# A change to a kernel

A Trainium2 kernel in raw Bass. Each change is traced through the code before it is run; then its result is given, and at the end why.

## The inputs

From the reference program:

~~~python
kernel_name = 'mk_perceiver_d1_seqx_r4_abe5f5'
~~~

The reference program's inputs, by name, type and shape:

~~~text
x: float32 [1, 128, 256]
ctx_1024: float32 [1, 12544, 256]
L0_xattn_W_q: float32 [256, 256]
L0_xattn_b_q: float32 [256]
L0_xattn_W_k: float32 [256, 256]
L0_xattn_b_k: float32 [256]
L0_xattn_W_v: float32 [256, 256]
L0_xattn_b_v: float32 [256]
L0_xattn_W_o: float32 [256, 256]
L0_xattn_b_o: float32 [256]
L0_attn_w_q: float32 [1024, 256]
L0_attn_w_kv: float32 [128, 256]
L0_attn_w_out: float32 [256, 1024]
L0_attn_ln_g: float32 [256]
L0_attn_ln_b: float32 [256]
L0_attn_lno_g: float32 [256]
L0_attn_lno_b: float32 [256]
L0_ffn_Wqkv: float32 [6, 256, 3072]
L0_ffn_q_scale: float32 [6, 64]
L0_ffn_k_scale: float32 [6, 64]
L0_ffn_Wo: float32 [6, 1024, 256]
L0_ffn_ln_g: float32 [6, 256]
L0_ffn_ln_b: float32 [6, 256]
L0_ffn_W1: float32 [6, 256, 1364]
L0_ffn_b1: float32 [6, 1364]
L0_ffn_W2: float32 [6, 682, 256]
L0_ffn_b2: float32 [6, 256]
~~~

## The kernel

This version passes the check below. Parts that the changes do not touch are left out, as marked.

~~~python
from contextlib import ExitStack
import concourse.bass as bass
import numpy as np
from concourse import mybir
F32 = mybir.dt.float32
BF16 = mybir.dt.bfloat16
I32 = mybir.dt.int32
ALU = mybir.AluOpType
ACT = mybir.ActivationFunctionType
AX_X = mybir.AxisListType.X
P = 128
D = 256
DB = D // P
S = 12544
XH, XD = 16, 16
HT = P // XD
XS = float(XD) ** -0.5
C1 = 448
N1 = S // C1
C2 = 128
N2 = S // C2
UNIT = 2 * C2
NU = S // UNIT
GR = 32
NG = D // GR
COPIED = (0, 1, 3, 4, 6, 7)
DIRECT = (2, 5)
VW = XD + 1
H, HD = 16, 64
INNER = H * HD
HP = H // 2
FF = 682
FB = -(-FF // P)
FR = FF - (FB - 1) * P
DEPTH = 6
WINDOW = 64
MQA_SCALE = float(HD) ** -1.0
QK_SCALE = 8.0
EPS = 1e-5
MASKED = -1e30
NORM_FLOOR = 1e-12
NEWTON = 3
ROOT_STEPS = 1 + 3 * NEWTON
ROOT_GUESS = float(0x5F3759DF)
IDENT, SHIFT, HEADM, GROUPM, CAUSAL, BAND, COSQ, SINQ, COSK, SINK, CONSTS = np.cumsum(
    [0, P, P, HT, 2, P, P, HD, HD, HD, HD]).tolist()
BQ, BK, LNG, LNB, FG, FBIAS, B1A, B1G, COLS = np.cumsum(
    [0, DB, DB, DB, DB, DB * DEPTH, DB * DEPTH, FB * DEPTH, FB * DEPTH]).tolist()
BV, BO, LOG, LOB, B2, QSC, KSC, ROWS = np.cumsum(
    [0, D, D, D, D, D * DEPTH, HD * DEPTH, HD * DEPTH]).tolist()
ROW_FEATURE = np.arange(D).reshape(DB, P // GR, GR).transpose(0, 2, 1).reshape(D)
def constants():
# ... lines 53 to 56 left out
    feature = ROW_FEATURE[:P]
    t[:, HEADM:HEADM + HT] = feature[:, None] // XD == np.arange(HT)[None, :]
    t[:, GROUPM:GROUPM + 2] = feature[:, None] % GR // XD == np.arange(2)[None, :]
    q, k = i[:, None], i[None, :]
    t[:, CAUSAL:CAUSAL + P] = np.where(k > q, MASKED, 0.0)
    t[:, BAND:BAND + P] = np.where((k > q) | (q > k + WINDOW), MASKED, 0.0)
    half = np.arange(0, HD, 2, dtype=np.float32)
# ... lines 64 to 72 left out
def build(nc, x, ctxT, wqT, wkT, wvT, woT, aq, akv, ao, wqkv, wo, w1, w2, cols, rows, consts, out):
    with ExitStack() as ctx:
        def sb(name, shape, dt=F32):
            return ctx.enter_context(nc.sbuf_tensor(name, shape, dt))
        known = {}
        def sem(name):
            if name not in known:
                known[name] = ctx.enter_context(nc.semaphore(name))
            return known[name]
        ps = ctx.enter_context(nc.psum_tensor("ps", [P, 8, 512], F32))
        def banks(a, n, inner):
            return ps[:, a:a + n, :].rearrange("p b (g c) -> p (b g) c", c=inner)
        arena = sb("arena", [P, DB * S])
        keysT = arena[:].rearrange("p (t n) -> p t n", t=DB)
        place = [0]
        def view(n, c=None):
            v = arena[:, place[0]:place[0] + n]
            place[0] += n
            return v if c is None else v.rearrange("p (g c) -> p g c", c=c)
# ... lines 92 to 104 left out
        keys16 = sb("keys16", [P, 2, DB, C1], BF16)
        ctx1 = sb("ctx1", [P, 2, DB, C1])
        ctx2 = sb("ctx2", [P, 2, DB, UNIT])
        qstack = sb("qstack", [P, 2, NG, 2 * P], BF16)
        kstack = sb("kstack", [P, 2, NG, UNIT], BF16)
# ... lines 110 to 116 left out
        akv_s = sb("akv_s", [P, DB, 2 * HD])
        ao_s = sb("ao_s", [P, HP, D])
        colv = sb("colv", [P, COLS])
        rowv = sb("rowv", [P, ROWS])
# ... lines 121 to 152 left out
        kparts = ctx1[:].rearrange("p a b n -> p (a b n)").bitcast(BF16)[:, 0:2 * 3 * DB * UNIT].rearrange(
            "p (u s b n) -> p u s b n", u=2, s=3, b=DB)
# ... lines 155 to 158 left out
        qdiag = flatstack[:, 3 * DB * P:3 * DB * P + 3 * DB * 2 * P].rearrange("p (s b n) -> p s b n", s=3, b=DB)
# ... lines 160 to 165 left out
        gel = expd[:, 1, HP * P:HP * P + FB * P].rearrange("p (f q) -> p f q", q=P)
        wq_s, wk_s, wv_s, wxo_s = (wx[:, n] for n in range(4))
        ident = con[:, IDENT:IDENT + P]
        shiftm = con[:, SHIFT:SHIFT + P]
        def blocks(w):
            return w.rearrange("(b p) n -> p b n", p=P)
        ctx_v = blocks(ctxT)
        def bc(v, g, c):
            return v.unsqueeze(2).to_broadcast([P, g, c])
        def bg(v, g, c):
            return v.unsqueeze(1).to_broadcast([P, g, c])
        def wait(eng, name, n):
            if not isinstance(n, int) or n > 0:
                eng.wait_ge(sem(name), n)
        def stacked(block, half_of, dst):
            rows_r = dst[GR * block:GR * (block + 1)]
            return [(rows_r[:, t * NG // DB:(t + 1) * NG // DB, :], half_of[:, t, :]) for t in range(DB)]
        block = ctx.enter_context(nc.Block())
        @block.sync
        def _(sp):
            def load(dst, src, name):
                sp.dma_start(dst, src).then_inc(sem(name), 16)
            load(xt[:], x, "x_in")
            load(con[:], consts, "con_in")
            load(colv[:], cols, "col_in")
            load(wq_s, blocks(wqT), "wq_in")
            load(wk_s, blocks(wkT), "wk_in")
            for c in range(2):
                load(ctx1[:, c], ctx_v[:, :, c * C1:(c + 1) * C1], f"ctx1_in{c}")
            load(wv_s, blocks(wvT), "wv_in")
            load(rowv[:], rows.partition_broadcast(P), "row_in")
            load(wxo_s, blocks(woT), "wxo_in")
            load(akv_s[:], blocks(akv), "akv_in")
            sp.wait_ge(sem("queries_split"), 1)
            sp.wait_ge(sem("qstack_zero"), 1)
            for half, parts in enumerate(((0, 0, 0, 1), (2, 1, 1))):
                for blk, s in enumerate(parts):
                    for dst, src in (stacked(blk, qdiag[:, s], qstack[:, half])):
                        load(dst, src, "queries_stacked")
            load(ao_s[:], blocks(ao), "ao_in")
            def load_values(u, b):
                wait(sp, "values_projected", u * 2 - 2)
                load(ctx2[:, b], ctx_v[:, :, bass.ds(u * UNIT, UNIT)], f"ctx2_in{b}")
            load_values(0, 0)
            load_values(1, 1)
            with sp.Fori(1, N1 // 2) as i:
                for b in range(2):
                    sp.wait_ge(sem("key_tiles_projected"), i * 4 + 2 * (b - 1))
                    load(ctx1[:, b], ctx_v[:, :, bass.ds(i * (2 * C1) + b * C1, C1)], f"ctx1_in{b}")
            def stack_keys(u, b):
                sp.wait_ge(sem("part3_ready"), u + 1)
                wait(sp, "scores_ready", u * 4 - 4)
                for blk, s in enumerate((0, 1, 2, 0)):
                    for dst, src in (stacked(blk, kparts[:, b, s], kstack[:, b])):
                        load(dst, src, f"stacked{b}")
            stack_keys(0, 0)
            stack_keys(1, 1)
            with sp.Fori(1, NU // 2) as i:
                for b in range(2):
                    load_values(i * 2 + b, b)
                    stack_keys(i * 2 + b, b)
            load_values(NU - 1, 0)
            stack_keys(NU - 1, 0)
            def w2_loads(w2_i):
                load(w2_s[:, 0:FB - 1, :], w2_i[0:(FB - 1) * P, :].rearrange("(b p) n -> p b n", p=P), "w2_in")
                load(w2_s[0:FR, FB - 1, :], w2_i[(FB - 1) * P:FF, :], "w2_in")
            sp.wait_ge(sem("rest_ready"), NU)
            load(aq_s, blocks(aq), "aq_in")
            load(wqkv_s, blocks(wqkv[0]), "wqkv_in")
            load(wo_s, blocks(wo[0]), "wo_in")
            load(w1_s, blocks(w1[0]), "w1_in")
            w2_loads(w2[0])
            with sp.Fori(1, DEPTH) as i:
                sp.wait_ge(sem("v_projected"), i * 2)
                load(wqkv_s, blocks(wqkv[bass.ds(i, 1)].rearrange("a c n -> (a c) n")), "wqkv_in")
                sp.wait_ge(sem("attn_projected"), i + 1)
                load(wo_s, blocks(wo[bass.ds(i, 1)].rearrange("a c n -> (a c) n")), "wo_in")
                sp.wait_ge(sem("lin_projected"), i)
                load(w1_s, blocks(w1[bass.ds(i, 1)].rearrange("a c n -> (a c) n")), "w1_in")
                sp.wait_ge(sem("ffn_projected"), i)
                w2_loads(w2[bass.ds(i, 1)].rearrange("a c n -> (a c) n"))
            sp.wait_ge(sem("result"), 1)
            load(out, xn[:], "stored")
            sp.wait_ge(sem("stored"), 16)
        @block.gpsimd
        def _(pool):
            nc.gpsimd.memset(runmax, -3e38).then_inc(sem("runmax_set"), 1)
            nc.gpsimd.memset(qstack[:, 1, :, :], 0.0).then_inc(sem("qstack_zero"), 1)
            nc.gpsimd.memset(ones16[:], 1.0).then_inc(sem("ones_set"), 1)
            nc.gpsimd.memset(zeros[:], 0.0).then_inc(sem("zeros_set"), 1)
            nc.gpsimd.memset(vaug[:], 1.0).then_inc(sem("vaug_set"), 1)
            nc.gpsimd.memset(kT2[:], 0.0).then_inc(sem("mqa_keys_zero"), 1)
            nc.gpsimd.memset(warm[:, 0:1], 0.0).then_inc(sem("gelu_warm"), 1)
            nc.gpsimd.memset(warm[:, 1:2], 0.0).then_inc(sem("exp_warm"), 1)
            pool.wait_ge(sem("con_in"), 16)
            nc.gpsimd.tensor_copy(ident16[:], ident)
            for m, c0 in enumerate((CAUSAL, BAND)):
                for k in range(4):
                    last = nc.gpsimd.tensor_copy(masks16[:, m, k, :], con[:, c0:c0 + P])
            last.then_inc(sem("masks_ready"), 1)
            def split_keys(u, b):
                pool.wait_ge(sem("part1_ready"), u + 1)
                wait(pool, "part3_ready", u)
                nc.gpsimd.tensor_tensor(krest, keysT[:, :, bass.ds(u * UNIT, UNIT)], kparts[:, b, 0], ALU.subtract)\
                    .then_inc(sem("rest_ready"), 1)
                pool.wait_ge(sem("part2_ready"), u + 1)
                nc.gpsimd.tensor_tensor(kparts[:, b, 2], krest, kparts[:, b, 1], ALU.subtract)\
                    .then_inc(sem("part3_ready"), 1)
            split_keys(0, 0)
            split_keys(1, 1)
            with pool.Fori(1, NU // 2) as i:
                for b in range(2):
                    split_keys(i * 2 + b, b)
            split_keys(NU - 1, 0)
            pool.wait_ge(sem("scores_ready"), 2 * N2)
            nc.gpsimd.memset(kT_s[:], 0.0).then_inc(sem("keys_zero"), 1)
            pool.wait_ge(sem("row_in"), 16)
            pool.wait_ge(sem("col_in"), 16)
            def layer_vectors(i):
                G = nc.gpsimd
                G.tensor_copy(fcol[:, 0:2 * DB].rearrange("p (b g) -> p g b", g=2),
                              colv[:, FG:B1A].rearrange("p (g l b) -> p g l b", g=2, b=DB)[:, :, bass.ds(i, 1), :]
                              .rearrange("p g l b -> p g (l b)"))
                G.tensor_copy(fcol[:, 2 * DB:].rearrange("p (g f) -> p g f", g=2),
                              colv[:, B1A:COLS].rearrange("p (g l f) -> p g l f", g=2, f=FB)[:, :, bass.ds(i, 1), :]
                              .rearrange("p g l f -> p g (l f)"))
                half = HD // 2
                for n, (r0, c0, s0) in enumerate(((QSC, COSQ, SINQ), (KSC, COSK, SINK))):
                    G.tensor_tensor(rtab[:, 2 * n, :], con[:, c0:c0 + HD], rowv[:, bass.ds(i * HD + r0, HD)], ALU.mult)
                    G.tensor_tensor(rtab[:, 2 * n + 1, 0:half], con[:, s0:s0 + half],
                                    rowv[:, bass.ds(i * HD + (r0 + half), half)], ALU.mult)
                    last = G.tensor_tensor(rtab[:, 2 * n + 1, half:HD], con[:, s0 + half:s0 + HD],
                                           rowv[:, bass.ds(i * HD + r0, half)], ALU.mult)
                last.then_inc(sem("layer_vectors_ready"), 1)
            layer_vectors(0)
            with pool.Fori(1, DEPTH) as i:
                pool.wait_ge(sem("u_ready"), i)
                layer_vectors(i)
        @block.tensor
        def _(pe):
            mm = nc.tensor.matmul
            def project(dst, lhsT, rhs):
                for n, (a, b) in enumerate(zip(lhsT, rhs)):
                    last = mm(dst, a, b, start=n == 0, stop=n == len(lhsT) - 1)
                return last
            def transpose_blocks(dst, src, n=DB):
                for b in range(n):
                    last = nc.tensor.transpose(dst[:, b, :], src[:, b * P:(b + 1) * P], ident)
                return last
# ... lines 315 to 323 left out
            def project_piece(b, n):
                t, k = divmod(n, DB)
                last = mm(ps[:, t, 0:C1], wk_s[:, k, t * P:(t + 1) * P], ctx1[:, b, k, :],
                          start=k == 0, stop=k == DB - 1)
                if k == DB - 1:
                    last.then_inc(sem("key_tiles_projected"), 1)
            def rough_scores(c, b, arrived=None):
                pe.wait_ge(sem("keys_rounded"), c + 1)
                for hp in range(XH // 2):
                    if hp in COPIED:
                        a = COPIED.index(hp)
                        b0 = 4 + 2 * (a % 2)
                        wait(pe, "rough_copied", c * len(COPIED) + (a - 1))
                        done = "rough_for_copy"
                    else:
                        b0 = 2
                        wait(pe, "maxima_taken", c * len(DIRECT) + DIRECT.index(hp))
                        done = "rough_for_max"
                    for k in range(2):
                        t, j = divmod(2 * hp + k, HT)
                        last = mm(ps[:, b0 + k, 0:C1], qbd16[:, t, j, :], keys16[:, b, t, :], start=True, stop=True)
                    last.then_inc(sem(done), 1)
                    if arrived is not None and hp % 2 == 0:
                        if hp == 0:
                            pe.wait_ge(sem(f"ctx1_in{b}"), arrived)
                        if hp % 4 == 0:
                            pe.wait_ge(sem("key_tiles_kept"), c * 2 + (3 + hp // 4))
                        project_piece(b, hp // 2)
            pe.wait_ge(sem("wk_in"), 16)
            for b in range(2):
                pe.wait_ge(sem(f"ctx1_in{b}"), 16)
                for n in range(2 * DB):
                    if b and n % DB == 0:
                        pe.wait_ge(sem("key_tiles_kept"), n // DB + 1)
                    project_piece(b, n)
            pe.wait_ge(sem("queries_ready"), 1)
            rough_scores(0, 0, 32)
            rough_scores(1, 1, 32)
            with pe.Fori(1, N1 // 2 - 1) as i:
                rough_scores(i * 2, 0, i * 16 + 32)
                rough_scores(i * 2 + 1, 1, i * 16 + 32)
            rough_scores(N1 - 2, 0)
            rough_scores(N1 - 1, 1)
            pe.wait_ge(sem("ones_set"), 1)
            pe.wait_ge(sem("maxima_spread"), 1)
            for n in range(4):
                last = mm(ps[:, n, :], ones16[:], spread[:, 4 * n:4 * n + 4, :].rearrange("p a b -> p (a b)"),
                          start=True, stop=True)
            last.then_inc(sem("shift_summed"), 1)
            pe.wait_ge(sem("zeros_set"), 1)
            def scores(c, j, arrived):
                b, ub = j % 2, j // 2
                pe.wait_ge(sem(f"ctx2_in{ub}"), arrived * 16)
                wait(pe, "values_kept", c - 1)
                cs = slice(b * C2, (b + 1) * C2)
                project(ps[:, 5 + b, 0:D], [ctx2[:, ub, k, cs] for k in range(DB)],
                        [wv_s[:, k, :] for k in range(DB)]).then_inc(sem("values_projected"), 1)
                pe.wait_ge(sem(f"stacked{ub}"), arrived * (16 * 4 * DB))
                for t in range(DB):
                    wait(pe, "scores_shifted", c * 2 + (t - 1))
                    for g in range(4 * t, 4 * t + 4):
                        for part in range(2):
                            last = mm(ps[:, g // 2, (g % 2) * 2 * P:(g % 2 + 1) * 2 * P], kstack[:, ub, g, cs],
                                      qstack[:, part, g, :], start=part == 0, stop=part == 1)
                    last.then_inc(sem("scores_ready"), 1)
            def weigh(c, b, last_step=False):
                pe.wait_ge(sem("values_kept"), c + 1)
                for t in range(DB):
                    pe.wait_ge(sem("exps_ready"), c * 2 + (t + 1))
                    for h in range(t * HT, (t + 1) * HT):
                        g, j = divmod(h, 4)
                        last = mm(ps[32 * j:32 * j + VW, 4, g * P:(g + 1) * P], vaug[:, b, h, :],
                                  expd[:, b, h * P:(h + 1) * P], start=False,
                                  stop=last_step, skip_group_check=True)
                last.then_inc(sem("step_weighed"), 1)
            pe.wait_ge(sem("wv_in"), 16)
            pe.wait_ge(sem("shift_ready"), 1)
            mm(ps[:, 4, :], zeros[:], shift[:, 0:512], start=True, stop=False,
               skip_group_check=True)
            pe.wait_ge(sem("queries_stacked"), 16 * 7 * DB)
            for c in range(4):
                scores(c, c, 1)
# ... lines 406 to 419 left out
            pe.wait_ge(sem("xnatT_ready"), 1)
            pe.wait_ge(sem("wxo_in"), 16)
            project(ps[:, 2, 0:D], [xT[:, b, :] for b in range(DB)],
                    [wxo_s[:, b, :] for b in range(DB)]).then_inc(sem("xattn_projected"), 1)
            def attention(n4, n, w, mask, qT, kT, v):
                for b in range(4):
# ... lines 426 to 454 left out
            pe.wait_ge(sem("aq_in"), 16)
            pe.wait_ge(sem("akv_in"), 16)
            xTb = [xT[:, b, :] for b in range(DB)]
            for r in (0, HD):
# ... lines 459 to 465 left out
            pe.wait_ge(sem("mqa_q_ready"), 1)
            pe.wait_ge(sem("ao_in"), 16)
            pe.wait_ge(sem("masks_ready"), 1)
            attention(0, 1, ao_s, 0, lambda k: qT_s[:, k, :], lambda k: kT2[:], lambda h: vmq[:])
            with pe.Fori(0, DEPTH) as i:
# ... lines 471 to 494 left out
                pe.wait_ge(sem("z_ready"), i * 2 + 2)
                mm(ps[:, 7, 0:P], shiftm, zt[:, P:2 * P], start=True, stop=True).then_inc(sem("z_shifted"), 1)
                pe.wait_ge(sem("f_normed"), i + 1)
                transpose_blocks(banks(0, 1, P), xn2).then_inc(sem("f_turned"), 1)
# ... lines 499 to 502 left out
                        m = P if f < FB - 1 else FR
                        c0 = g * FF + f * P
                        last = project(banks(b0, 2, P)[0:m, f, :], [w1_s[:, b, c0:c0 + m] for b in range(DB)], xTb)
                    last.then_inc(sem(name), 1)
                pe.wait_ge(sem("w2_in"), i * 32 + 32)
                pe.wait_ge(sem("u_ready"), i + 1)
                rowsof = [P] * (FB - 1) + [FR]
                project(ps[:, 5, 0:D], [uT[0:m, f, :] for f, m in enumerate(rowsof)],
                        [w2_s[0:m, f, :] for f, m in enumerate(rowsof)]).then_inc(sem("ffn_projected"), 1)
        @block.scalar
        def _(act):
            def copy(dst, src):
                return nc.scalar.activation(dst, src, ACT.Copy)
            act.wait_ge(sem("xq_turned"), 1)
            copy(xT[:], banks(7, 1, P)[:, 0:DB, :]).then_inc(sem("xqT_ready"), 1)
            def keep_tile(c, t):
                act.wait_ge(sem("key_tiles_projected"), c * 2 + (t + 1))
                nc.scalar.activation(keysT[:, t, bass.ds(c * C1, C1)], ps[:, t, 0:C1], ACT.Identity,
                                     bias=colv[:, BK + t:BK + t + 1]).then_inc(sem("key_tiles_kept"), 1)
            def copy_rough(c, next_two=True, next_one=True):
                for a in range(len(COPIED)):
                    n = c * len(COPIED) + a
                    act.wait_ge(sem("rough_for_copy"), n + 1)
                    wait(act, "maxima_merged", n - 1)
                    copy(copied[:, a % 2].rearrange("p (k n) -> p k n", k=2),
                         ps[:, 4 + 2 * (a % 2):6 + 2 * (a % 2), 0:C1]).then_inc(sem("rough_copied"), 1)
                    if a == 0 and next_one:
                        keep_tile(c + 1, 1)
                    if a == 3 and next_two:
                        keep_tile(c + 2, 0)
            act.wait_ge(sem("col_in"), 16)
            keep_tile(0, 0)
            keep_tile(0, 1)
            keep_tile(1, 0)
            copy_rough(0)
            copy_rough(1)
            with act.Fori(1, N1 // 2 - 1) as i:
                for b in range(2):
                    copy_rough(i * 2 + b)
            copy_rough(N1 - 2, False)
            copy_rough(N1 - 1, False, False)
            def first_part(u, b):
                wait(act, f"stacked{b}", (u - b) * (8 * 4 * DB))
                copy(kparts[:, b, 0], keysT[:, :, bass.ds(u * UNIT, UNIT)]).then_inc(sem("part1_ready"), 1)
            def second_part(u, b):
                act.wait_ge(sem("rest_ready"), u + 1)
                copy(kparts[:, b, 1], krest).then_inc(sem("part2_ready"), 1)
            for u in range(2):
                first_part(u, u)
                second_part(u, u)
            act.wait_ge(sem("shift_summed"), 1)
            copy(shift[:], ps[:, 0:4, :].rearrange("p a b -> p (a b)")).then_inc(sem("shift_ready"), 1)
            def exps(c, b, t):
                act.wait_ge(sem("scores_shifted"), c * 2 + (t + 1))
                half = expd[:, b, t * HT * P:(t + 1) * HT * P]
                nc.scalar.activation(half, half, ACT.Exp, scale=XS).then_inc(sem("exps_ready"), 1)
            def unit(u, b, ahead=True):
                exps(u * 2, 0, 0)
                if ahead:
                    first_part(u + 2, b)
                exps(u * 2, 0, 1)
                exps(u * 2 + 1, 1, 0)
                if ahead:
                    second_part(u + 2, b)
                exps(u * 2 + 1, 1, 1)
            with act.Fori(0, NU // 2 - 1) as i:
                for b in range(2):
                    unit(i * 2 + b, b)
            unit(NU - 3, 0)
            unit(NU - 2, 1, False)
            unit(NU - 1, 0, False)
            act.wait_ge(sem("step_weighed"), N2)
            copy(oT_s, ps[:, 4, :]).then_inc(sem("xout_kept"), 1)
            act.wait_ge(sem("xnat_turned"), 1)
            copy(xT[:], banks(1, 1, P)[:, 0:DB, :]).then_inc(sem("xnatT_ready"), 1)
            def attention(n4, n):
                for h in range(H):
                    if h % 4 == 0:
                        act.wait_ge(sem("bias_ready"), n4 + (h // 4 + 1))
                    last = nc.scalar.activation(probs[:, h, :], banks(4, 4, P)[:, h, :], ACT.Exp,
                                                scale=expscale[:, h:h + 1], bias=expbias[:, h:h + 1],
                                                accum_out=ssum[:, h:h + 1])
                    if h % 4 == 3:
                        last.then_inc(sem("sim_exp"), 1)
            def turned(n4, n):
                for b in (0, 2):
                    act.wait_ge(sem("probs_turned"), n4 + (b + 1))
                    copy(probsT[:, 4 * b:4 * b + 4, :], banks(b, 1, P)).then_inc(sem("probsT_even"), 1)
                act.wait_ge(sem("weighed"), n * 2 - 1)
                copy(outT[:, 0:4, :], banks(4, 1, P)).then_inc(sem("outT_lo"), 1)
            act.wait_ge(sem("xa_turned"), 1)
            for b in range(DB):
                last = nc.scalar.activation(xT[:, b, :], ps[:, 7, b * P:(b + 1) * P], ACT.Identity,
                                            scale=colv[:, LNG + b:LNG + b + 1], bias=colv[:, LNB + b:LNB + b + 1])
            last.then_inc(sem("xaT_ready"), 1)
            act.wait_ge(sem("mqa_q_projected"), 1)
            copy(qT_s, banks(0, 2, P)).then_inc(sem("mqa_q_ready"), 1)
            attention(0, 1)
            turned(0, 1)
            with act.Fori(0, DEPTH) as i:
                act.wait_ge(sem("z_turned"), i + 1)
                copy(xT[:], banks(0, 1, P)[:, 0:DB, :]).then_inc(sem("zT_ready"), 1)
                for name, n in (("k", 1), ("q", 0), ("v", 2)):
                    for k in range(2):
                        act.wait_ge(sem(f"{name}_projected"), i * 2 + (k + 1))
                        h0 = n * H + k * HP
                        copy(qkv_s[:, h0:h0 + HP, :], banks(2 + 2 * n + k, 1, HD)).then_inc(sem(f"{name}_half_kept"), 1)
                    if name == "v":
                        break
                    act.wait_ge(sem(f"{name}_half_kept"), i * 2 + 2)
                    nc.scalar.activation(squares[:, n * H:(n + 1) * H, :], qkv_s[:, n * H:(n + 1) * H, :], ACT.Square)\
                        .then_inc(sem(f"{name}_squared"), 1)
                act.wait_ge(sem("k_turned"), i + 1)
                copy(kT_s[0:HD, :, 0:P], banks(0, 2, P)[0:HD]).then_inc(sem("kT_lo"), 1)
                act.wait_ge(sem("q_turned"), i + 1)
                copy(qT_s, banks(2, 2, P)).then_inc(sem("qT_ready"), 1)
                attention(i * 4 + 4, i + 2)
                act.wait_ge(sem("gelu_warm"), i + 1)
                nc.scalar.activation(warm[:, 0:1], con[:, IDENT:IDENT + 1], ACT.Gelu).then_inc(sem("gelu_warm"), 1)
                turned(i * 4 + 4, i + 2)
                act.wait_ge(sem("f_turned"), i + 1)
                for b in range(DB):
                    last = nc.scalar.activation(xT[:, b, :], ps[:, 0, b * P:(b + 1) * P], ACT.Identity,
                                                scale=fcol[:, 2 * b:2 * b + 1], bias=fcol[:, 2 * b + 1:2 * b + 2])
                last.then_inc(sem("fT_ready"), 1)
                act.wait_ge(sem("gate_projected"), i + 1)
                for f in range(FB):
                    m = P if f < FB - 1 else FR
                    nc.scalar.activation(gel[0:m, f, :], banks(3, 2, P)[0:m, f, :], ACT.Gelu,
                                         bias=fcol[0:m, 2 * DB + FB + f:2 * DB + FB + f + 1])\
                        .then_inc(sem("gelu_ready"), 1)
                act.wait_ge(sem("exp_warm"), i + 1)
                nc.scalar.activation(warm[:, 1:2], con[:, IDENT:IDENT + 1], ACT.Exp).then_inc(sem("exp_warm"), 1)
        @block.vector
        def _(dve):
            V = nc.vector
            def link(ins, name, n=1):
                ins.then_inc(sem(name), 1)
                dve.wait_ge(sem(name), n)
            def inverse_root(y, v, a, name, n):
                link(V.tensor_scalar(y.bitcast(I32), v.bitcast(I32), -0.5, ROOT_GUESS, ALU.mult, ALU.add),
                     name, n + 1)
                for k in range(NEWTON):
                    link(V.tensor_tensor(a, y, y, ALU.mult), name, n + (3 * k + 2))
                    link(V.scalar_tensor_tensor(out=a, in0=a, scalar=-0.5, in1=v, op0=ALU.mult, op1=ALU.mult),
                         name, n + (3 * k + 3))
                    link(V.scalar_tensor_tensor(out=y, in0=a, scalar=1.5, in1=y, op0=ALU.add, op1=ALU.mult),
                         name, n + (3 * k + 4))
            def normalize(dst, src, run):
                n = run * (3 + ROOT_STEPS)
                link(V.bn_stats(stats[:, 0, :], src), "norm_steps", n + 1)
                link(V.bn_aggr(mv[:], stats[:, 0, :]), "norm_steps", n + 2)
                link(V.tensor_scalar(mv[:, 1:2], mv[:, 1:2], EPS, None, ALU.add), "norm_steps", n + 3)
                inverse_root(rstd[:], mv[:, 1:2], newt[:, 0, 0:1], "norm_steps", n + 3)
                return V.tensor_scalar(dst, src, mv[:, 0:1], rstd[:, 0:1], ALU.subtract, ALU.mult)
            V.memset(expscale[:], MQA_SCALE)
            V.memset(negscale[:], -MQA_SCALE)
            dve.wait_ge(sem("x_in"), 16)
            normalize(xn[:], xt[:], 0).then_inc(sem("xq_normed"), 1)
            dve.wait_ge(sem("col_in"), 16)
            dve.wait_ge(sem("con_in"), 16)
            dve.wait_ge(sem("queries_projected"), 1)
            for t in range(DB):
                for j in range(HT):
                    V.tensor_scalar(qbd16[:, t, j, :], ps[:, 6, t * P:(t + 1) * P], colv[:, BQ + t:BQ + t + 1],
                                    con[:, HEADM + j:HEADM + j + 1], ALU.add, ALU.mult)
                last = V.tensor_scalar(queries[:, t, :], ps[:, 6, t * P:(t + 1) * P], colv[:, BQ + t:BQ + t + 1],
                                       None, ALU.add)
            last.then_inc(sem("queries_ready"), 1)
            def round_keys(c, b):
                dve.wait_ge(sem("key_tiles_kept"), c * 2 + 2)
                wait(dve, "rough_for_copy", (c - 1) * len(COPIED))
                wait(dve, "rough_for_max", (c - 1) * len(DIRECT))
                V.tensor_copy(keys16[:, b], keysT[:, :, bass.ds(c * C1, C1)]).then_inc(sem("keys_rounded"), 1)
            def take_maxima(c, b, more=True):
                for hp in range(XH // 2):
                    if hp in COPIED:
                        a = COPIED.index(hp)
                        n = c * len(COPIED) + a
                        dve.wait_ge(sem("rough_copied"), n + 1)
                        V.tensor_tensor(runmax[:, a], runmax[:, a], copied[:, a % 2], ALU.max)\
                            .then_inc(sem("maxima_merged"), 1)
                    else:
                        dve.wait_ge(sem("rough_for_max"), c * len(DIRECT) + (DIRECT.index(hp) + 1))
                        V.reduce_max(maxpart[:, bass.ds(c, 1), 2 * hp:2 * hp + 2].rearrange("p c h -> p (c h)"),
                                     ps[:, 2:4, 0:C1], AX_X).then_inc(sem("maxima_taken"), 1)
                    if hp == 3 and more:
                        round_keys(c + 1, 1 - b)
            round_keys(0, 0)
            dve.wait_ge(sem("queries_ready"), 1)
            left = queries
            for part in range(3):
                link(V.tensor_copy(qparts[:, part], left[:]), "query_part", 2 * part + 1)
                for k in range(2):
                    last = V.tensor_scalar(qdiag[:, part, :, k * P:(k + 1) * P], qparts[:, part],
                                           con[:, GROUPM + k:GROUPM + k + 1], None, ALU.mult)
                if part < 2:
                    link(V.tensor_tensor(queries[:], queries[:], qparts[:, part], ALU.subtract),
                         "query_part", 2 * part + 2)
            last.then_inc(sem("queries_split"), 1)
            dve.wait_ge(sem("runmax_set"), 1)
            take_maxima(0, 0)
            take_maxima(1, 1)
            with dve.Fori(1, N1 // 2 - 1) as i:
                for b in range(2):
                    take_maxima(i * 2 + b, b)
            take_maxima(N1 - 2, 0)
            take_maxima(N1 - 1, 1, False)
            dve.wait_ge(sem("masks_ready"), 1)
            dve.wait_ge(sem("maxima_merged"), N1 * len(COPIED))
            rm = runmax.rearrange("p a (k n) -> p (a k) n", k=2)
            for fold in range(2):
                n = C1 >> (fold + 1)
                link(V.tensor_tensor(rm[:, :, 0:n], rm[:, :, 0:n], rm[:, :, n:2 * n], ALU.max), "folded", fold + 1)
            for a, hp in enumerate(COPIED):
                V.reduce_max(xmax[:, 2 * hp:2 * hp + 2], rm[:, 2 * a:2 * a + 2, 0:C1 // 4], AX_X)
            dve.wait_ge(sem("maxima_taken"), N1 * len(DIRECT))
            for hp in DIRECT:
                last = V.reduce_max(xmax[:, 2 * hp:2 * hp + 2],
                                    maxpart[:, :, 2 * hp:2 * hp + 2].rearrange("p c h -> p h c"), AX_X)
            link(last, "xmax_ready")
            for h in range(XH):
                last = V.tensor_scalar(spread[:, h, :], ident16[:], xmax[:, h:h + 1], None, ALU.mult)
            last.then_inc(sem("maxima_spread"), 1)
            dve.wait_ge(sem("vaug_set"), 1)
            dve.wait_ge(sem("shift_ready"), 1)
            def step(b, n, weighed=None):
                if weighed is not None:
                    dve.wait_ge(sem("step_weighed"), weighed)
                for t in range(DB):
                    dve.wait_ge(sem("scores_ready"), n + (t + 1))
                    cut = slice(t * HT * P, (t + 1) * HT * P)
                    V.tensor_tensor(expd[:, b, cut], ps[:, 2 * t:2 * t + 2, :].rearrange("p a b -> p (a b)"),
                                    shift[:, cut], ALU.subtract).then_inc(sem("scores_shifted"), 1)
                V.tensor_copy(vaug[:, b, :, 0:XD], ps[:, 5 + b, 0:D].rearrange("p (h d) -> p h d", d=XD))\
                    .then_inc(sem("values_kept"), 1)
# ... lines 739 to 743 left out
            dve.wait_ge(sem("xout_turned"), 1)
            dve.wait_ge(sem("row_in"), 16)
            oview = ps[:, 0, :].rearrange("p (h c) -> p h c", c=32)
            link(V.reciprocal(sinv[:].unsqueeze(2), oview[:, :, XD:XD + 1]), "xsum_inverted")
            o3 = onat.rearrange("p (h d) -> p h d", d=XD)
            link(V.tensor_tensor(o3, oview[:, :, 0:XD], bc(sinv[:], XH, XD), ALU.mult), "xout_divided")
            V.tensor_tensor(onat, onat, rowv[:, BV:BV + D], ALU.add).then_inc(sem("xout_normed"), 1)
            link(V.tensor_tensor(zb[:], xt[:], rowv[:, BO:BO + D], ALU.add), "xb_ready")
            dve.wait_ge(sem("xattn_projected"), 1)
# ... lines 753 to 785 left out
            with dve.Fori(0, DEPTH) as i:
                dve.wait_ge(sem("layer_vectors_ready"), i + 1)
                for name, n in (("k", 1), ("q", 0)):
# ... lines 789 to 810 left out
                    if name == "k":
                        V.tensor_tensor(dst, dst, bc(rnrm[:, n, :], H, HD), ALU.mult).then_inc(sem("k_rotated"), 1)
                V.tensor_scalar(expscale[:], rnrm[:, 0, :], QK_SCALE, None, ALU.mult)
                link(V.tensor_scalar(negscale[:], rnrm[:, 0, :], -QK_SCALE, None, ALU.mult), "scales_ready", i + 1)
# ... lines 815 to 817 left out
                dve.wait_ge(sem("attn_projected"), i + 2)
                V.tensor_tensor(zt[:], zt[:], ps[:, 6, 0:D], ALU.add).then_inc(sem("z_ready"), 1)
                dve.wait_ge(sem("z_ready"), i * 2 + 2)
                V.bn_stats(stats[:, 0, :], zt[:, 0:P])
                dve.wait_ge(sem("z_shifted"), i + 1)
                link(V.bn_stats(stats[:, 1, :], ps[:, 7, 0:P]), "f_steps", i * (3 + ROOT_STEPS) + 1)
                V.tensor_tensor(zb[:], zt[:], rowv[:, bass.ds(i * D + B2, D)], ALU.add).then_inc(sem("zb_ready"), 1)
                link(V.bn_aggr(mv[:], stats[:].rearrange("p a b -> p (a b)")), "f_steps",
                     i * (3 + ROOT_STEPS) + 2)
# ... lines 827 to 841 left out
                dve.wait_ge(sem("ffn_projected"), i + 1)
                V.tensor_tensor(zt[:], zb[:], ps[:, 5, 0:D], ALU.add).then_inc(sem("z_ready"), 1)
            dve.wait_ge(sem("z_ready"), 2 * DEPTH + 1)
            V.tensor_tensor(xn[:], xt[:], zt[:], ALU.add).then_inc(sem("result"), 1)
_OUT = (P, D)
def kernel(**inputs):
# ... lines 848 to 852 left out
    def turn(w):
        return _np.ascontiguousarray(w.T)
    def cols(v, n):
        v = v.reshape(-1, v.shape[-1])
        full = _np.zeros((v.shape[0], n * P), v.dtype)
        full[:, :v.shape[1]] = v
        return full.reshape(v.shape[0] * n, P).T
    b1 = a["L0_ffn_b1"]
    colv = _np.ascontiguousarray(_np.concatenate([
        cols(a["L0_xattn_b_q"][ROW_FEATURE], DB), cols(a["L0_xattn_b_k"][ROW_FEATURE], DB), cols(a["L0_attn_ln_g"], DB),
        cols(a["L0_attn_ln_b"], DB), cols(a["L0_ffn_ln_g"], DB), cols(a["L0_ffn_ln_b"], DB),
        cols(b1[:, :FF], FB), cols(b1[:, FF:], FB)], axis=1))
    rowv = _np.concatenate([a[k].reshape(-1) for k in (
        "L0_xattn_b_v", "L0_xattn_b_o", "L0_attn_lno_g", "L0_attn_lno_b", "L0_ffn_b2",
        "L0_ffn_q_scale", "L0_ffn_k_scale")])
# ... lines 868 to 878 left out
    args = [nc.dram_tensor(n, v.shape, _mybir.dt.from_np(v.dtype), kind="ExternalInput").ap()
            for n, v in arrays.items()]
    args.append(nc.dram_tensor("out_dram", _OUT, _mybir.dt.float32, kind="ExternalOutput").ap())
# ... lines 882 to 885 left out
~~~

## The check

Each version is built for the chip and then run in the instruction-level simulator with its race detector on. The run must end, and the outputs must be finite and agree with the reference within bounds. A version can fail by a data race, a semaphore race, a deadlock, NaN or inf, wrong values, a read of memory that it has not written, or a refusal by the build. The simulator fills memory that was never written with NaN and refuses most reads of bytes that still belong to an earlier tile. The race detector takes semaphore waits and drains, with what follows from them, as order. Queue order serves between TensorE's matmuls and transposes, except in the row-tile case below; on another engine it does not order a compute instruction's write after an earlier compute instruction's read, whatever the distance. It also counts as data races, when nothing orders them, two engines on one PSUM bank and 32-partition quadrant, reads included; two matmuls from different row tiles of one tiling mode into one bank and quadrant; and two Pool instructions in which different Q7 cores both read or both write the same 16 partitions, the cores being counted from each operand's start partition. A wait on an engine's compute instruction covers its earlier compute instructions. Most reads of SBUF or PSUM bytes last written under another tensor's name are refused, padding included.

## Change 1, to the kernel above

~~~diff
--- before.py
+++ after.py
@@ -23,8 +23,8 @@
 NU = S // UNIT
 GR = 32
 NG = D // GR
-COPIED = (0, 1, 3, 4, 6, 7)
-DIRECT = (2, 5)
+COPIED = (1, 2, 3, 5, 6, 7)
+DIRECT = (0, 4)
 VW = XD + 1
 H, HD = 16, 64
 INNER = H * HD
@@ -192,31 +192,36 @@
             load(wk_s, blocks(wkT), "wk_in")
             for c in range(2):
                 load(ctx1[:, c], ctx_v[:, :, c * C1:(c + 1) * C1], f"ctx1_in{c}")
-            load(wv_s, blocks(wvT), "wv_in")
-            load(rowv[:], rows.partition_broadcast(P), "row_in")
-            load(wxo_s, blocks(woT), "wxo_in")
-            load(akv_s[:], blocks(akv), "akv_in")
+            def load_values(u, b):
+                wait(sp, "values_projected", u * 2 - 2)
+                load(ctx2[:, b], ctx_v[:, :, bass.ds(u * UNIT, UNIT)], f"ctx2_in{b}")
+            def load_ctx(c, b):
+                sp.wait_ge(sem("key_tiles_projected"), c * 2 - 2)
+                load(ctx1[:, b], ctx_v[:, :, bass.ds(c * C1, C1)], f"ctx1_in{b}")
+            load_ctx(2, 0)
+            load_ctx(3, 1)
             sp.wait_ge(sem("queries_split"), 1)
             sp.wait_ge(sem("qstack_zero"), 1)
             for half, parts in enumerate(((0, 0, 0, 1), (2, 1, 1))):
                 for blk, s in enumerate(parts):
-                    for dst, src in (stacked(blk, qdiag[:, s], qstack[:, half])):
+                    for dst, src in stacked(blk, qdiag[:, s], qstack[:, half]):
                         load(dst, src, "queries_stacked")
-            load(ao_s[:], blocks(ao), "ao_in")
-            def load_values(u, b):
-                wait(sp, "values_projected", u * 2 - 2)
-                load(ctx2[:, b], ctx_v[:, :, bass.ds(u * UNIT, UNIT)], f"ctx2_in{b}")
+            with sp.Fori(2, N1 // 2) as i:
+                for b in range(2):
+                    load_ctx(i * 2 + b, b)
+            load(wv_s, blocks(wvT), "wv_in")
             load_values(0, 0)
             load_values(1, 1)
-            with sp.Fori(1, N1 // 2) as i:
-                for b in range(2):
-                    sp.wait_ge(sem("key_tiles_projected"), i * 4 + 2 * (b - 1))
-                    load(ctx1[:, b], ctx_v[:, :, bass.ds(i * (2 * C1) + b * C1, C1)], f"ctx1_in{b}")
+            sp.wait_ge(sem("queries_stacked"), 16 * 7 * DB)
+            load(rowv[:], rows.partition_broadcast(P), "row_in")
+            load(wxo_s, blocks(woT), "wxo_in")
+            load(akv_s[:], blocks(akv), "akv_in")
+            load(ao_s[:], blocks(ao), "ao_in")
             def stack_keys(u, b):
                 sp.wait_ge(sem("part3_ready"), u + 1)
                 wait(sp, "scores_ready", u * 4 - 4)
                 for blk, s in enumerate((0, 1, 2, 0)):
-                    for dst, src in (stacked(blk, kparts[:, b, s], kstack[:, b])):
+                    for dst, src in stacked(blk, kparts[:, b, s], kstack[:, b]):
                         load(dst, src, f"stacked{b}")
             stack_keys(0, 0)
             stack_keys(1, 1)
@@ -263,6 +268,17 @@
                 for k in range(4):
                     last = nc.gpsimd.tensor_copy(masks16[:, m, k, :], con[:, c0:c0 + P])
             last.then_inc(sem("masks_ready"), 1)
+            def round_keys(c, b):
+                pool.wait_ge(sem("tile0_kept"), c + 1)
+                pool.wait_ge(sem("tile1_kept"), c + 1)
+                wait(pool, "rough_for_copy", (c - 1) * len(COPIED))
+                wait(pool, "rough_for_max", (c - 1) * len(DIRECT))
+                nc.gpsimd.tensor_copy(keys16[:, b], keysT[:, :, bass.ds(c * C1, C1)]).then_inc(sem("keys_rounded"), 1)
+            round_keys(0, 0)
+            round_keys(1, 1)
+            with pool.Fori(1, N1 // 2) as i:
+                for b in range(2):
+                    round_keys(i * 2 + b, b)
             def split_keys(u, b):
                 pool.wait_ge(sem("part1_ready"), u + 1)
                 wait(pool, "part3_ready", u)
@@ -347,14 +363,14 @@
                         if hp == 0:
                             pe.wait_ge(sem(f"ctx1_in{b}"), arrived)
                         if hp % 4 == 0:
-                            pe.wait_ge(sem("key_tiles_kept"), c * 2 + (3 + hp // 4))
+                            pe.wait_ge(sem(f"tile{hp // 4}_kept"), c + 2)
                         project_piece(b, hp // 2)
             pe.wait_ge(sem("wk_in"), 16)
             for b in range(2):
                 pe.wait_ge(sem(f"ctx1_in{b}"), 16)
                 for n in range(2 * DB):
                     if b and n % DB == 0:
-                        pe.wait_ge(sem("key_tiles_kept"), n // DB + 1)
+                        pe.wait_ge(sem(f"tile{n // DB}_kept"), 1)
                     project_piece(b, n)
             pe.wait_ge(sem("queries_ready"), 1)
             rough_scores(0, 0, 32)
@@ -515,32 +531,29 @@
                 return nc.scalar.activation(dst, src, ACT.Copy)
             act.wait_ge(sem("xq_turned"), 1)
             copy(xT[:], banks(7, 1, P)[:, 0:DB, :]).then_inc(sem("xqT_ready"), 1)
-            def keep_tile(c, t):
-                act.wait_ge(sem("key_tiles_projected"), c * 2 + (t + 1))
-                nc.scalar.activation(keysT[:, t, bass.ds(c * C1, C1)], ps[:, t, 0:C1], ACT.Identity,
-                                     bias=colv[:, BK + t:BK + t + 1]).then_inc(sem("key_tiles_kept"), 1)
-            def copy_rough(c, next_two=True, next_one=True):
+            def keep_tile0(c):
+                act.wait_ge(sem("key_tiles_projected"), c * 2 + 1)
+                nc.scalar.activation(keysT[:, 0, bass.ds(c * C1, C1)], ps[:, 0, 0:C1], ACT.Identity,
+                                     bias=colv[:, BK:BK + 1]).then_inc(sem("tile0_kept"), 1)
+            def copy_rough(c, more=True):
                 for a in range(len(COPIED)):
                     n = c * len(COPIED) + a
                     act.wait_ge(sem("rough_for_copy"), n + 1)
                     wait(act, "maxima_merged", n - 1)
                     copy(copied[:, a % 2].rearrange("p (k n) -> p k n", k=2),
                          ps[:, 4 + 2 * (a % 2):6 + 2 * (a % 2), 0:C1]).then_inc(sem("rough_copied"), 1)
-                    if a == 0 and next_one:
-                        keep_tile(c + 1, 1)
-                    if a == 3 and next_two:
-                        keep_tile(c + 2, 0)
+                    if a == 2 and more:
+                        keep_tile0(c + 2)
             act.wait_ge(sem("col_in"), 16)
-            keep_tile(0, 0)
-            keep_tile(0, 1)
-            keep_tile(1, 0)
+            keep_tile0(0)
+            keep_tile0(1)
             copy_rough(0)
             copy_rough(1)
             with act.Fori(1, N1 // 2 - 1) as i:
                 for b in range(2):
                     copy_rough(i * 2 + b)
             copy_rough(N1 - 2, False)
-            copy_rough(N1 - 1, False, False)
+            copy_rough(N1 - 1, False)
             def first_part(u, b):
                 wait(act, f"stacked{b}", (u - b) * (8 * 4 * DB))
                 copy(kparts[:, b, 0], keysT[:, :, bass.ds(u * UNIT, UNIT)]).then_inc(sem("part1_ready"), 1)
@@ -561,9 +574,9 @@
                 if ahead:
                     first_part(u + 2, b)
                 exps(u * 2, 0, 1)
-                exps(u * 2 + 1, 1, 0)
                 if ahead:
                     second_part(u + 2, b)
+                exps(u * 2 + 1, 1, 0)
                 exps(u * 2 + 1, 1, 1)
             with act.Fori(0, NU // 2 - 1) as i:
                 for b in range(2):
@@ -669,12 +682,11 @@
                 last = V.tensor_scalar(queries[:, t, :], ps[:, 6, t * P:(t + 1) * P], colv[:, BQ + t:BQ + t + 1],
                                        None, ALU.add)
             last.then_inc(sem("queries_ready"), 1)
-            def round_keys(c, b):
-                dve.wait_ge(sem("key_tiles_kept"), c * 2 + 2)
-                wait(dve, "rough_for_copy", (c - 1) * len(COPIED))
-                wait(dve, "rough_for_max", (c - 1) * len(DIRECT))
-                V.tensor_copy(keys16[:, b], keysT[:, :, bass.ds(c * C1, C1)]).then_inc(sem("keys_rounded"), 1)
-            def take_maxima(c, b, more=True):
+            def keep_tile1(c):
+                dve.wait_ge(sem("key_tiles_projected"), c * 2 + 2)
+                V.tensor_scalar(keysT[:, 1, bass.ds(c * C1, C1)], ps[:, 1, 0:C1], colv[:, BK + 1:BK + 2], None,
+                                ALU.add).then_inc(sem("tile1_kept"), 1)
+            def take_maxima(c, more=True):
                 for hp in range(XH // 2):
                     if hp in COPIED:
                         a = COPIED.index(hp)
@@ -686,9 +698,9 @@
                         dve.wait_ge(sem("rough_for_max"), c * len(DIRECT) + (DIRECT.index(hp) + 1))
                         V.reduce_max(maxpart[:, bass.ds(c, 1), 2 * hp:2 * hp + 2].rearrange("p c h -> p (c h)"),
                                      ps[:, 2:4, 0:C1], AX_X).then_inc(sem("maxima_taken"), 1)
-                    if hp == 3 and more:
-                        round_keys(c + 1, 1 - b)
-            round_keys(0, 0)
+                    if hp == 0 and more:
+                        keep_tile1(c + 1)
+            keep_tile1(0)
             dve.wait_ge(sem("queries_ready"), 1)
             left = queries
             for part in range(3):
@@ -701,13 +713,13 @@
                          "query_part", 2 * part + 2)
             last.then_inc(sem("queries_split"), 1)
             dve.wait_ge(sem("runmax_set"), 1)
-            take_maxima(0, 0)
-            take_maxima(1, 1)
+            take_maxima(0)
+            take_maxima(1)
             with dve.Fori(1, N1 // 2 - 1) as i:
                 for b in range(2):
-                    take_maxima(i * 2 + b, b)
-            take_maxima(N1 - 2, 0)
-            take_maxima(N1 - 1, 1, False)
+                    take_maxima(i * 2 + b)
+            take_maxima(N1 - 2)
+            take_maxima(N1 - 1, False)
             dve.wait_ge(sem("masks_ready"), 1)
             dve.wait_ge(sem("maxima_merged"), N1 * len(COPIED))
             rm = runmax.rearrange("p a (k n) -> p (a k) n", k=2)
~~~

### Trace

1. Hunks in order.
   - COPIED/DIRECT: heads re-dealt, still six and two.
   - sync: `load_ctx` replaces the old loop body. Chunks 2 and 3 now load before the stacked queries; wv, ctx2, rowv, wxo, akv and ao load later. A `queries_stacked` wait is added.
   - gpsimd: takes over `round_keys` (keys16, `keys_rounded`).
   - tensor: `key_tiles_kept` splits into `tile0_kept` and `tile1_kept`.
   - scalar: `keep_tile0` only (bank 0), plus `second_part` one place earlier.
   - vector: `keep_tile1` (bank 1 to keysT row 1) replaces its rounding.

2. Head deal. COPIED indices are a=0..5 for hp 1,2,3,5,6,7, using banks 4-5 or 6-7 by a%2. DIRECT hp 0 and 4 use banks 2-3.
   - PE wait for copied: `c * len(COPIED) + (a - 1)`. For n=6c+a it needs n-1 copies, so copy n-2, the last user of those banks, is finished.
   - Direct: c=0 hp 0 waits 0, hp 4 waits 1; c=1 hp 0 waits 2. Each covers the previous reduce of banks 2-3.
   - xmax: six pairs come from runmax by `enumerate(COPIED)` and two from maxpart at columns 0-1 and 8-9. All 16 heads are filled, and the largest maxpart column falls from 11 to 9.

3. sync, `load_ctx`. It waits `c * 2 - 2`: 2 for c=2, 4 for c=3, 6 for c=4, 52 for c=27. Chunk c-2 ends at count 2(c-1), so PE's reads of the buffer are complete. The old `i * 4 + 2 * (b - 1)` gives the same numbers.
   - Could two loads on one `ctx1_in` semaphore be in flight together? Chunk 4 is issued after count 6, reached only by PE instructions behind its wait for 32 on `ctx1_in0`. One load per semaphore at a time; the full-count rule in the Trainium skill's DMA page is met.
   - Could SP stall at `queries_split` with PE needing a chunk? Chunks 2 and 3 are already issued. The DVE split needs `queries_ready` and `keep_tile1(0)`, which needs count 2 from PE's opening projections. No chunk from 4 on is needed for that, so SP gets through.

4. sync, moved loads. PE waits `wv_in`, `ctx2_in`, `wxo_in`, `akv_in` and `ao_in` before their uses; gpsimd and vector wait `row_in`. All are issued before `stack_keys(0, 0)`, and the SP waits preceding them depend only on the rough phase. The increment order on each `ctx2_in` is unchanged. The wait `16 * 7 * DB` = 224 matches 4+3 parts times two loads times 16; it makes the qdiag reads land before kstack is rewritten.

5. gpsimd `round_keys`. Operands: keysT and keys16, both SBUF, fp32 to bf16, so there is no PSUM operand.
   - Trips: c=0,1 by hand, then `Fori(1, N1 // 2)` with N1=28 gives 2..27. All 28 are covered, and PE waits `keys_rounded` c+1.
   - Read after write: tile0 and tile1 both at c+1 mean chunk c of both tiles is written.
   - Write after read: c=2 waits 6 and 2, which are all matmuls of chunk 0, the last user of keys16[:,0]. c=27 waits 156 and 52, all of chunk 25.
   - Deadlock? Rounding c+1 needs rough chunk c-1 complete and tiles of c+1. Tile 0 of c+1 is kept during `copy_rough(c-1)`; tile 1 after hp 0 of chunk c. None needs keys16 of chunk c+1. Masks before it need only `con_in`.

6. Tile keeping. `project_piece` issues at hp 0,2 (tile 0) and 4,6 (tile 1) of chunk c for chunk c+2.
   - Before bank 0: tile0_kept c+2, i.e. chunk c+1 kept. At c=0 it is 2, from the prelude `keep_tile0(1)`. At c=10 it is 12, from `copy_rough(9)` calling `keep_tile0(11)`.
   - Before bank 1: tile1_kept c+2, from `keep_tile1(c + 1)` after hp 0 of the same chunk. That DVE step needs rough hp 0 of chunk c, issued before PE's wait, and count 2(c+1)+2, reached in chunk c-1 or the prologue.
   - ACT at a==2 wants count 2(c+2)+1, reached by the piece after hp 2. PE issues that piece before hp 3, whose own completion ACT also awaits. No cycle.
   - Last trips: `copy_rough(25)` keeps chunk 27, calls 26 and 27 keep none; `take_maxima(26)` keeps chunk 27, call 27 none. 28 increments each.
   - PE prologue: chunk 1 waits tile0_kept 1 and tile1_kept 1, given by `keep_tile0(0)` and `keep_tile1(0)`. DVE reaches the latter after `queries_projected`; its PE increment is not printed, though nothing printed from the `wk_in` wait to `queries_ready` contains it.

7. Banks and operands. ACT reads bank 0 and DVE bank 1, each fenced from PE by its own semaphore and by `key_tiles_projected`. `V.tensor_scalar` has one PSUM tensor and a [P,1] SBUF scalar, fp32 into SBUF, with `col_in` already awaited on DVE: legal.

8. Does ACT's `first_part(0)` read keysT row 1 with no wait on `tile1_kept`? Its last rough copy has n=167 and waits maxima_merged 166, the count through a=3 of chunk 27 on DVE. `keep_tile1(27)` lies in `take_maxima(26)`, an earlier DVE instruction, which that wait covers. The same copy waits for PE's last rough matmuls, so ctx1 is free for kparts.
   - PE reuses banks 0-3 after `maxima_spread`; that follows DVE's bank 1 reads, and through rough_copied ACT's bank 0 reads.
   - SP overwrites the arena after `rest_ready` NU, a gpsimd increment behind all its rounding reads. The tile waits there also cover both writers.

9. `second_part` earlier. It waits `rest_ready` u+3, which gpsimd gives after `part1_ready` u+3, issued by the `first_part` just above, and its own earlier `part3_ready`. No exp, score or weigh is in that chain. krest is rewritten only after part3, which follows part2, so ACT's read is ordered.

10. Removed waits: DVE's key_tiles_kept, rough_for_copy and rough_for_max all served the moved copy. DVE still waits rough_copied and rough_for_max for its own reads. No printed user of `key_tiles_kept` remains. One more semaphore and one gpsimd loop are small growth.

11. Weighing: no fault is followed to the end. The riskiest new access is ACT's read of DVE-written keysT row 1, closed by `wait(act, "maxima_merged", n - 1)`. The forecast is that the check is passed.

Verdict before the run: it passes the check (chance of passing: 90 in 100).

### Result

The version passed the check.

## Why change 1 passed

A near version failed with a data race:

~~~text
RaceCondition: Single-core race (core 0)
WRITE(kstack) without proper synchronization with prior op READ(kstack) that updates queries_stacked to 80, but this WRITE only waited on queries_stacked >= 0. Both are SDMA packets (numbered per (queue, engine) ring, over the whole run, in the order their producers registered them): prior is packets on HWDGE queue of SP (qSPDynamicHW) engines 0,1,2,3,4,5,6,7,8,9,10,11,12,13,14,15 (#40 on engine 0); current is packets on HWDGE queue of SP (qSPDynamicHW) engines 0,1,2,3,4,5,6,7,8,9,10,11,12,13,14,15 (#54 on engine 0): the two DMAs spray these bytes over their engines differently (or the simulat [cut]
[cut]
~~~

From that version to this one:

~~~diff
--- before.py
+++ after.py
@@ -196,11 +196,9 @@
                 wait(sp, "values_projected", u * 2 - 2)
                 load(ctx2[:, b], ctx_v[:, :, bass.ds(u * UNIT, UNIT)], f"ctx2_in{b}")
-            with sp.Fori(1, N1 // 2) as i:
-                for b in range(2):
-                    sp.wait_ge(sem("key_tiles_projected"), i * 4 + 2 * (b - 1))
-                    load(ctx1[:, b], ctx_v[:, :, bass.ds(i * (2 * C1) + b * C1, C1)], f"ctx1_in{b}")
-            load(wv_s, blocks(wvT), "wv_in")
-            load_values(0, 0)
-            load_values(1, 1)
+            def load_ctx(c, b):
+                sp.wait_ge(sem("key_tiles_projected"), c * 2 - 2)
+                load(ctx1[:, b], ctx_v[:, :, bass.ds(c * C1, C1)], f"ctx1_in{b}")
+            load_ctx(2, 0)
+            load_ctx(3, 1)
             sp.wait_ge(sem("queries_split"), 1)
             sp.wait_ge(sem("qstack_zero"), 1)
@@ -209,4 +207,11 @@
                     for dst, src in stacked(blk, qdiag[:, s], qstack[:, half]):
                         load(dst, src, "queries_stacked")
+            with sp.Fori(2, N1 // 2) as i:
+                for b in range(2):
+                    load_ctx(i * 2 + b, b)
+            load(wv_s, blocks(wvT), "wv_in")
+            load_values(0, 0)
+            load_values(1, 1)
+            sp.wait_ge(sem("queries_stacked"), 16 * 7 * DB)
             load(rowv[:], rows.partition_broadcast(P), "row_in")
             load(wxo_s, blocks(woT), "wxo_in")
~~~

The easiest thing to break was the reuse of kstack. The `queries_stacked` loads read `qdiag`, and `stack_keys` later writes kstack; the message calls both accesses kstack.

The near run reports a write to kstack against a read that raises `queries_stacked` to 80, the fifth of fourteen loads, with only `queries_stacked >= 0` waited. There every ctx1 load, wv and both ctx2 loads were issued before the stacked loads. What followed them (rowv, wxo, akv, ao) is awaited by nothing on the way to `part3_ready`.

This version adds `sp.wait_ge(sem("queries_stacked"), 16 * 7 * DB)`, that is 224, the full count of all fourteen, before `stack_keys(0, 0)`. The rule is the Trainium skill's DMA page: a wait on the earlier DMA's full semaphore count shows that it is done.

The version also issues ctx1 chunks 4 to 27 after the stacked loads. That order likely protected the starting kernel, which has no such SP wait: PE awaits `ctx1_in`, the chain runs on to `part3_ready`, and the same page says a later descriptor's completion means earlier reads on that queue and engine are finished. The explicit wait and the new order were not run apart.

On a chip. No chip run of this version is shown, and a pass in the simulator leaves that open.

The trace in hindsight. The forecast was right. Step 4 decided it: it counted 224 and said the wait "makes the qdiag reads land before kstack is rewritten", which is the near version's race. It rested on a left-out line, since the aliasing of `flatstack` with kstack is not printed; the message confirms it. Step 11 named keysT row 1 as the riskiest access; that read is closed as step 8 says (166 merges reach a=3 of chunk 27, behind `keep_tile1(27)`), but the near run points to kstack instead. Step 6 leaned on the unprinted `queries_projected` increment; the pass settles that it comes in time in the simulator, along with the deadlock questions of steps 3, 5, 6 and 9.

To carry over. When DMA loads are reordered on a queue, check every buffer that an earlier DMA reads and a later one overwrites: a load moved ahead may have been the only awaited one behind that read, and then a wait on the read's own full semaphore count, or an awaited load put back behind the read on that queue and its engines, orders the overwrite.
